# A change to a kernel

A Trainium2 kernel in Tile for eight cores. Each change is traced through the code before it is run; then its result is given, and at the end why.

## The inputs

From the reference program:

~~~python
kernel_name = 'mk_rec_standalone_d1_rec_r8_cb001e'
_drawn_inputs = setup_float32
def setup_float32(seed: int=0):
    np.random.seed(seed)
    _w = jnp.asarray
    def _rec_inputs():
        import jax
        import jax.numpy as jnp
        _rk = jax.random.key(0)
        r_inputs = -0.000849101 + 1.0004 * jax.random.normal(jax.random.fold_in(_rk, 1), (512, 39, 16), jnp.float32)
        return r_inputs
    r_inputs = _rec_inputs()
    def _L0_rec_setup():
        import jax, jax.numpy as jnp
        import numpy as np
        B, F0, D = (256, 39, 16)
        LAYER_SIZES = [128, 128, 128]
        key = jax.random.key(0)
        ks = jax.random.split(key, 1 + 2 * len(LAYER_SIZES))
        inputs = jax.random.normal(ks[0], (B, F0, D), dtype=jnp.float32)
        out = {'inputs': inputs}
        field_nums = [F0]
        for i, size in enumerate(LAYER_SIZES):
            fk = field_nums[-1]
            fan_in = F0 * fk
            scale = np.sqrt(2.0 / (fan_in + size)).astype(np.float32)
            out[f'w{i}'] = jax.random.normal(ks[1 + 2 * i], (F0, fk, size), dtype=jnp.float32) * scale
            out[f'b{i}'] = jnp.zeros((size,), dtype=jnp.float32)
            field_nums.append(size // 2)
        return out
    _L0_rec_all = _L0_rec_setup()
    _L0_rec_in = {k: v for k, v in _L0_rec_all.items() if k in ('w0', 'w1', 'w2', 'b0', 'b1', 'b2')}
    del _L0_rec_all
    return {'r_inputs': r_inputs, 'L0_rec_w0': _L0_rec_in['w0'], 'L0_rec_w1': _L0_rec_in['w1'], 'L0_rec_w2': _L0_rec_in['w2'], 'L0_rec_b0': _L0_rec_in['b0'], 'L0_rec_b1': _L0_rec_in['b1'], 'L0_rec_b2': _L0_rec_in['b2']}
def setup_float32(seed=0):
    import zlib
    import numpy as np
    out = dict(_drawn_inputs(seed))
    spreads = {'L0_rec_b0': (0.0, 0.1), 'L0_rec_b1': (0.0, 0.1), 'L0_rec_b2': (0.0, 0.1)}
    factors = {}
    for name, (base, spread) in spreads.items():
        noise = np.random.default_rng([zlib.crc32(name.encode()), seed]).standard_normal(out[name].shape)
        drawn = base * np.exp(spread * noise) if base else spread * noise
        out[name] = jnp.asarray(drawn.astype(out[name].dtype))
    for name, factor in factors.items():
        out[name] = (out[name] * factor).astype(out[name].dtype)
    return out
def setup_inputs():
    return {k: jnp.asarray(v).astype(jnp.bfloat16) for k, v in setup_float32(0).items()}
~~~

## The kernel

This version passes the check below.

~~~python
from contextlib import ExitStack
import concourse.bass as bass
import ml_dtypes
import numpy as np
from concourse import mybir
BF = mybir.dt.bfloat16
F32 = mybir.dt.float32
ALU = mybir.AluOpType
ACTF = mybir.ActivationFunctionType
AX = mybir.AxisListType
EQ = ALU.is_equal
BLOC = 64
NC = 4
NS = 12
NB = BLOC // NC
N = NB * 16
H = BLOC // 2
FIELDS = [list(range(a, a + 15, 2)) for a in (0, 1, 16, 17)] + [list(range(31, 39))]
XA, XB = 0, 2
def pair4(p, g):
    if p < 112:
        return 32 + p // 16, 2 * (p % 16) + g
    e, i = divmod(p - 112, 7)
    return 32 + i, 32 + (i + 2 * e + g) % 7
def input_shard_spec():
    return {"r_inputs": (("core_a", "core_b", "hbm"), None, None)}
def tables():
    tab, tab2 = np.zeros((39, 7, 128), np.float32), np.zeros((49, 5, 128), np.float32)
    for p in range(128):
        kl, h8 = divmod(p, 8)
        for g in range(2):
            tab[2 * kl + g, XA + g, p] = 1
        for t in range(5):
            tab[FIELDS[t][h8], XB + t, p] = t < 4 or h8 > 0
        for g in range(2 * (p < 126)):
            i, j = pair4(p, g)
            tab2[i, 0, p] = tab2[j, 1 + g, p] = 1
            if j >= 32:
                tab2[7 * (i - 32) + j - 32, 3 + g, p] = tab2[7 * (j - 32) + i - 32, 3 + g, p] = 1
    return [t.reshape(len(t), -1).astype(ml_dtypes.bfloat16) for t in (tab, tab2)]
def kernel(tc, ins, outs):
    nc = tc.nc
    x, out = ins["r_inputs"], outs[0]
    w0, w1, w2 = ins["L0_rec_w0"], ins["L0_rec_w1"], ins["L0_rec_w2"]
    bs = [ins["L0_rec_b0"], ins["L0_rec_b1"], ins["L0_rec_b2"]]
    t1, t2 = tables()
    tab_d = nc.inline_tensor(t1)
    tab2_d = nc.inline_tensor(t2)
    with tc.sbuf_pool(name="c", bufs=1) as cp, tc.sbuf_pool(name="zp", bufs=6) as zp, \
            tc.tile_pool(name="dr", bufs=1, space=bass.MemoryType.DRAM) as dr, \
            tc.tile_pool(name="pz", bufs=3, space=bass.MemoryType.PSUM) as pz, \
            tc.tile_pool(name="pb", bufs=4, space=bass.MemoryType.PSUM) as pb, \
            tc.tile_pool(name="ps", bufs=1, space=bass.MemoryType.PSUM) as ps, \
            tc.manual_schedule():
        xA = cp.tile([128, NB, 16], BF, name="xA")
        xB = cp.tile([128, NB, 16], BF, name="xB")
        tab = cp.tile([128, 7 * 128], BF, name="tab")
        tab2 = cp.tile([128, 5 * 128], BF, name="tab2")
        spr = cp.tile([128, 4, 16, 8], BF, name="spr")
        xs = dr.tile([42, H * 16], BF, name="xs")
        w0s = cp.tile([128, 5, 2, 128], BF, name="w0s")
        wT = cp.tile([128, 2, 128], BF, name="wT")
        w4p = [cp.tile([128, 2, 128], BF, name=f"w4p{i}") for i in range(2)]
        w0c = cp.tile([128, 3, 128], BF, name="w0c")
        w4 = cp.tile([128, 2, 128], BF, name="w4")
        bb = cp.tile([128, 3], BF, name="bb")
        bias = cp.tile([128, 3], F32, name="bias")
        wl = [cp.tile([128, 5, 4, 128], BF, name=f"wl{i}") for i in range(2)]
        xb = cp.tile([128, 2, 5, 2 * N], BF, name="xb")
        xa = cp.tile([128, 2, 2, 2 * N], BF, name="xa")
        y4 = cp.tile([128, 2, 2 * N], BF, name="y4")
        a4 = cp.tile([128, 2, 2, 2 * N], BF, name="a4")
        r = [cp.tile([128, BLOC, 16], BF, name=f"r{i}") for i in range(3)]
        xk = [cp.tile([128, 2, 4, 2 * N], BF, name=f"xk{i}") for i in range(2)]
        S = [cp.tile([128, 192], BF, name=f"S{i}") for i in range(3)]
        one = cp.tile([128, 1], BF, name="one")
        ident = cp.tile([128, 128], BF, name="ident")
        idm = cp.tile([128, 16, 8], BF, name="idm")
        mask = cp.tile([128, 1], F32, name="mask")
        pre = cp.tile([1, 1], BF, name="pre")
        idmf = idm[:].rearrange("p k h -> p (k h)")
        def cols(c):
            return slice(c * N, (c + 1) * N)
        def at(tile, s, c):
            return tile[:, c // 2, s, (c % 2) * N:(c % 2 + 1) * N]
        def fields(w, t):
            f = FIELDS[t]
            return w[f[0]:f[-1] + 1:f[1] - f[0]]
        def ldw0(eng, t):
            if t in (1, 3):
                eng.dma_start(out=w0s[:, t, 1], in_=fields(w0, t)[:, 1:32:2, :].rearrange("h k s -> k h s"))
            else:
                eng.dma_start(out=w0s[:, t].rearrange("p g s -> p (g s)"),
                              in_=fields(w0, t)[:, 0:32, :].rearrange("h (k g) s -> k h (g s)", g=2))
        def ldwT(eng, i):
            eng.dma_start(out=wT[:, i], in_=w0[1:32:2, 16 * i:16 * i + 15:2, :])
        def ldw(eng, i, t):
            eng.dma_start(out=wl[i][:, t].rearrange("p g s -> p (g s)"),
                          in_=fields((w1, w2)[i], t).rearrange("h (k g) s -> k h (g s)", g=4))
        lo, hi, both = slice(0, N), slice(N, 2 * N), slice(0, 2 * N)
        def zero_fill(eng, t):
            eng.memset(t.bitcast(F32), 0.0)
        def ldbias(eng, i):
            eng.dma_start(out=bb[:, i:i + 1], in_=bs[i][:].rearrange("(s o) -> s o", o=1))
        nc.vector.memset(one[:], 1.0)
        zero_fill(nc.gpsimd, xA[:].rearrange("p b d -> p (b d)"))
        zero_fill(nc.vector, tab[:])
        zero_fill(nc.vector, xB[:].rearrange("p b d -> p (b d)"))
        zero_fill(nc.vector, tab2[:])
        zero_fill(nc.vector, w0c[:].rearrange("p g s -> p (g s)"))
        nc.sync.dma_start(out=xA[0:39], in_=x[0:NB].rearrange("b h d -> h b d"))
        nc.sync.dma_start(out=tab[0:39], in_=tab_d[:, :])
        nc.sync.dma_start(out=tab2[0:49], in_=tab2_d[:, :])
        nc.sync.dma_start(out=xB[0:39], in_=x[NB:H].rearrange("b h d -> h b d"))
        ldw0(nc.sync, 0)
        nc.sync.dma_start(out=xs[0:39].rearrange("h (b d) -> h b d", d=16), in_=x[H:].rearrange("b h d -> h b d"))
        ldw0(nc.sync, 2)
        ldw0(nc.sync, 1)
        ldw0(nc.sync, 3)
        nc.sync.dma_start(out=xs[39:42].rearrange("h (b d) -> h b d", d=16), in_=x[H:, 32:35].rearrange("b h d -> h b d"))
        nc.gpsimd.dma_start(out=w4p[0][0:112].rearrange("p g s -> p (g s)"), in_=w0[32:39, 0:32, :].rearrange("i (m g) s -> i m (g s)", g=2))
        nc.gpsimd.affine_select(out=ident[:], in_=one[:].to_broadcast([128, 128]), pattern=[[-1, 128]], base=0,
                                channel_multiplier=1, compare_op=EQ, fill=0.0)
        for g in range(2):
            nc.gpsimd.dma_start(out=w4p[1][0:112, g], in_=w0[g:32:2, 32:39, :].rearrange("m i s -> i m s"))
        nc.gpsimd.dma_start(out=w0c[0:49, 1], in_=w0[32:39, 32:39, :])
        ldwT(nc.gpsimd, 0)
        ldwT(nc.gpsimd, 1)
        ldbias(nc.gpsimd, 0)
        for t in range(4):
            ldw(nc.gpsimd, 0, t)
        ldbias(nc.gpsimd, 1)
        ldbias(nc.gpsimd, 2)
        zero_fill(nc.vector, y4[96:128, 1])
        zero_fill(nc.vector, a4[96:128, 1].rearrange("p g n -> p (g n)"))
        for t in S:
            zero_fill(nc.vector, t[:])
        nc.scalar.activation(pre[:], one[0:1, :], ACTF.Relu)
        nc.scalar.copy(spr[:], ident[:].rearrange("p (k g) -> p g k", g=4)[:, :, 0:16].unsqueeze(3).to_broadcast([128, 4, 16, 8]))
        nc.vector.tensor_copy(idm[:, :, 1:8], ident[:].rearrange("p (k h) -> p k h", h=8)[:, :, 1:8])
        nc.vector.memset(idm[:, :, 0], 0.0)
        with nc.allow_low_precision("0/1"):
            nc.vector.tensor_reduce(mask[:], idmf, AX.X, ALU.max)
        def busy(n):
            pw = ps.tile([128, 512], F32, name="s")
            for _ in range(n):
                nc.tensor.matmul(pw[:], one[:].to_broadcast([128, 128]), one[:].to_broadcast([128, 512]), start=True, stop=True)
        busy(6)
        def rep(us, q, dst, copy, tab=tab):
            w = q.stop - q.start
            p = pb.tile([128, 512], F32, name="pb")
            for i, u in enumerate(us):
                nc.tensor.matmul(p[:, i * w:(i + 1) * w], tab[:, u:u + 128],
                                 (xB if q.start else xA)[:].rearrange("p b d -> p (b d)"), start=True, stop=True)
            copy(dst, p[:, 0:len(us) * w] if len(us) == 1 else p[:].rearrange("p (u n) -> p u n", u=len(us)))
        act, dve = nc.scalar.copy, nc.vector.tensor_copy
        def rep_xa(c, copy):
            rep((128 * XA, 128 * (XA + 1)), cols(c), at(xa, slice(0, 2), c), copy)
        def rep_xb(c, t, copy):
            rep((128 * (XB + t), 128 * (XB + t + 2)), cols(c), at(xb, slice(t, t + 3, 2), c), copy)
        def rep_x4(c, copy):
            rep((128 * (XB + 4),), cols(c), at(xb, 4, c), copy)
        def rep_y4(c, copy):
            rep((0,), cols(c), y4[:, c // 2, half(c)], copy, tab2)
        def rep_a4(c, copy):
            rep((128, 256), cols(c), at(a4, slice(0, 2), c), copy, tab2)
        def half(c):
            return slice((c % 2) * N, (c % 2 + 1) * N)
        def mult(eng, dst, a, b):
            eng.tensor_tensor(dst, a, b, op=ALU.mult)
        def prod0(p, q, part, eng):
            n = q.stop - q.start
            b, a = xb[:, p, :, q], xa[:, p, :, q]
            zt = zp.tile([128, 2, 2, n] if part == 0 else [128, 2, n], BF, name=f"z{min(part, 1)}_{n}")
            if part == 0:
                mult(eng, zt[:], b[:, 0:3:2].unsqueeze(2).to_broadcast([128, 2, 2, n]), a.unsqueeze(1).to_broadcast([128, 2, 2, n]))
                return [(w0s[:, 2 * i, g], zt[:, i, g]) for i in range(2) for g in range(2)]
            if part == 1:
                mult(eng, zt[:], b[:, 1:4:2], a[:, 1:2].to_broadcast([128, 2, n]))
                return [(w0s[:, 2 * i + 1, 1], zt[:, i]) for i in range(2)]
            mult(eng, zt[:], y4[:, p, q].unsqueeze(1).to_broadcast([128, 2, n]), a4[:, p, :, q])
            return [(w4[:, g], zt[:, g]) for g in range(2)]
        def prod(li, p, q, g0, ng, eng=None):
            n = q.stop - q.start
            t = slice(0, 4) if eng is None else slice(4, 5)
            nt = t.stop - t.start
            zt = zp.tile([128, ng, nt, n], BF, name=f"zt{ng}_{nt}_{n}")
            mult(eng or nc.vector, zt[:], xb[:, p, t, q].unsqueeze(1).to_broadcast([128, ng, nt, n]),
                 xk[li - 1][:, p, g0:g0 + ng, q].unsqueeze(2).to_broadcast([128, ng, nt, n]))
            return [(wl[li - 1][:, t.start + u, g0 + g], zt[:, g, u]) for g in range(ng) for u in range(nt)]
        def mm(z, pairs, first=False, last=False, q=slice(0, None)):
            for i, (w, m) in enumerate(pairs):
                nc.tensor.matmul(z, w, m[:, q], start=first and i == 0, stop=last and i == len(pairs) - 1)
        def relu(z, li, c, n=1):
            nc.scalar.activation(r[li][:, c * NB:(c + n) * NB].rearrange("p b d -> p (b d)"), z[:], ACTF.Relu, bias=bias[:, li:li + 1])
        def spread(li, c, gs=range(4), eng=nc.sync, n=1):
            q = half(c) if n == 1 else both
            for g in gs:
                eng.dma_start(out=xk[li][:, c // 2, g, q], in_=r[li][g:64:4, c * NB:(c + n) * NB].rearrange("p b d -> p (b d)").unsqueeze(1).to_broadcast([16, 8, n * N]))
        def zero():
            return pz.tile([128, N], F32, name="z")
        def dsum(li, c, b0=0):
            lo = 64 if li < 2 else 0
            q = slice(c * NB + b0, c * NB + NB)
            with nc.allow_low_precision("f32 sum of 16, rounded once to the output type"):
                nc.vector.tensor_reduce(S[li][lo:128, q], r[li][lo:128, q], AX.X, ALU.add)
        def asum(li, b):
            lo = 64 if li < 2 else 0
            with nc.allow_low_precision("f32 sum of 16, rounded once to the output type"):
                nc.scalar.activation(r[li][lo:, b], r[li][lo:, b], ACTF.Relu, accum_out=S[li][lo:, b:b + 1])
        def asums(n):
            for _ in range(n):
                asum(*sums.pop(0))
        def drop_spare(i):
            nc.scalar.activation(wl[i][:, 4], wl[i][:, 4], ACTF.Copy, scale=mask[:])
        sums = [(0, b) for b in range(NB, BLOC)] + [(1, b) for b in range(NB, 2 * NB)]
        def spread_pe(c, i, copy):
            p = pb.tile([128, 512], F32, name="pb")
            for g in range(2):
                nc.tensor.matmul(p[:, g * N:(g + 1) * N], spr[:, 2 * i + g].rearrange("p k h -> p (k h)"),
                                 r[0][:, c * NB:(c + 1) * NB].rearrange("p b d -> p (b d)"), start=True, stop=True)
            if i:
                copy(xk[0][:, c // 2, 2 * i:2 * i + 2, half(c)], p[:].rearrange("p (u n) -> p u n", u=2))
            return p
        rep_xb(0, 0, act)
        rep_xa(0, dve)
        rep_xb(0, 1, act)
        rep_y4(0, act)
        rep_a4(0, act)
        a0, a1, a2 = [prod0(0, lo, k, nc.vector) for k in range(3)]
        nc.vector.tensor_tensor(w0s[:, 0:3:2, 1], w0s[:, 0:3:2, 1], wT[:, 0:2], op=ALU.add)
        nc.vector.tensor_copy(bias[:, 0:1], bb[:, 0:1])
        p4 = pb.tile([128, 512], F32, name="pb")
        for i, (u, w) in enumerate(((ident[0:112], w4p[0][0:112]), (ident[0:112], w4p[1][0:112]), (tab2[:, 384:512], w0c[:, 1:3]), (tab2[:, 512:640], w0c[:, 0:2]))):
            nc.tensor.matmul(p4[:, 0:256], u, w.rearrange("p g s -> p (g s)"), start=i == 0, stop=i == 3)
        act(w4[:].rearrange("p g s -> p (g s)"), p4[:, 0:256])
        rep_xb(1, 0, act)
        z0 = zero()
        mm(z0[:], a0[0::2], first=True)
        rep_xa(1, act)
        rep_x4(0, dve)
        mm(z0[:], a2)
        mm(z0[:], a1)
        mm(z0[:], a0[1::2], last=True)
        relu(z0, 0, 0)
        rep_xb(1, 1, act)
        b0 = prod0(0, hi, 0, nc.vector)
        rep_y4(1, dve)
        b1 = prod0(0, hi, 1, nc.vector)
        z1 = zero()
        p = spread_pe(0, 0, act)
        act(xk[0][:, 0, 0, lo], p[:, lo])
        rep_a4(1, act)
        act(xk[0][:, 0, 1, lo], p[:, hi])
        mm(z1[:], b0, first=True)
        spread_pe(0, 1, act)
        rep_x4(1, act)
        nc.sync.dma_start(out=xa[:, 1].rearrange("p g n -> p (g n)"), in_=xs[0:32].rearrange("(k g) n -> k (g n)", g=2).unsqueeze(1).to_broadcast([16, 8, 4 * N]))
        for a in range(2):
            nc.sync.dma_start(out=xb[:, 1, 2 * a:2 * a + 2].rearrange("p g n -> p (g n)"), in_=xs[16 * a:16 * a + 16].rearrange("(h q) n -> h (q n)", q=2).unsqueeze(0).to_broadcast([16, 8, 4 * N]))
        v = xs[32:42]
        nc.sync.dma_start(out=y4[0:112, 1], in_=xs[32:39].unsqueeze(1).to_broadcast([7, 16, 2 * N]))
        nc.sync.dma_start(out=a4[0:112, 1].rearrange("p g n -> p (g n)"), in_=xs[0:32].rearrange("(m g) n -> m (g n)", g=2).unsqueeze(0).to_broadcast([7, 16, 4 * N]))
        nc.sync.dma_start(out=y4[112:126, 1], in_=xs[32:39].unsqueeze(0).to_broadcast([2, 7, 2 * N]))
        nc.sync.dma_start(out=a4[112:126, 1].rearrange("p g n -> p (g n)"), in_=bass.AP(v.tensor, v.offset, [[4 * N, 2], [2 * N, 7], [1, 4 * N]]))
        ldw(nc.sync, 0, 4)
        mm(z1[:], b1)
        e = [prod(1, 0, lo, 0, 1)]
        b2 = prod0(0, hi, 2, nc.vector)
        e += [prod(1, 0, lo, g, 1) for g in (1, 2, 3)]
        zA = zero()
        mm(zA[:], e[0][:3], first=True)
        mm(z1[:], b2, last=True)
        relu(z1, 0, 1)
        spread(0, 1)
        nc.sync.dma_start(out=xb[:, 1, 4], in_=xs[31:39].unsqueeze(0).to_broadcast([16, 8, 2 * N]))
        mm(zA[:], e[1][:3])
        mm(zA[:], e[2][:3])
        for w in e[:3]:
            mm(zA[:], w[3:])
        mm(zA[:], e[3])
        e4 = prod(1, 0, lo, 0, 2, nc.gpsimd)
        ldw(nc.gpsimd, 1, 2)
        asums(10)
        for c, q in ((2, lo), (3, hi)):
            k = [prod0(1, q, 0, nc.vector), prod0(1, q, 1, nc.gpsimd)]
            k.append(prod0(1, q, 2, nc.vector))
            if c == 3:
                nc.vector.tensor_copy(bias[:, 1:3], bb[:, 1:3])
                e4 += prod(1, 0, lo, 2, 2, nc.gpsimd)
                spread(0, 2, [3], nc.gpsimd)
            z = zero()
            for w in k:
                mm(z[:], w, first=w is k[0], last=w is k[2])
            relu(z, 0, c)
            spread(0, c, range(3 if c == 2 else 4))
            asums(6 if c == 2 else 3)
        mm(zA[:], e4, last=True)
        relu(zA, 1, 0)
        spread(1, 0, (0, 1))
        asums(9)
        sizes = (64, 32, 16, 16)
        mine = [cp.tile([k, 128], BF, name=f"mine{i}") for i, k in enumerate(sizes)]
        every = [cp.tile([k, 8, 128], BF, name=f"every{i}") for i, k in enumerate(sizes)]
        orow = out[:, :].rearrange("(r b) s -> b r s", r=8)
        stack = ExitStack()
        re = cp.tile([128, NB, 16], BF, name="re")
        Se = cp.tile([128, 16], BF, name="Se")
        def send(cc, i, tp, b0, n, c0):
            act(mine[i][:], tp[0:n, 0:128])
            sem = cc.sems[i]
            inc = cc.remote_dma_broadcast_einops(every[i][:], mine[i][:], remote_sem=sem, repeat="R p f -> S p R f")
            cc.wait_inc(sem, inc, acquire=[every[i][:]])
            nc.sync.dma_start(out=orow[b0:b0 + n, :, c0:c0 + 128], in_=every[i][:])
        def flip(li, b0, n, tp, c0):
            lo = 64 if li < 2 else 0
            nc.tensor.matmul(tp[:, c0:c0 + 128 - lo], S[li][:, b0:b0 + 128], ident[:, lo:128], start=True, stop=True)
        seq = [(1, 1), (1, 2), (1, 3), (2, 0), (2, 1), (2, 2), (2, 3)]
        dsums = [[(0, 0)], [], [(1, 0)], [(1, 2)], [(1, 3)], [(2, 0), (2, 1)], [(2, 2)]]
        for n, (li, c) in enumerate(seq):
            z = zero()
            if n < 6:
                w = []
                for g in (0, 2) if n < 3 else (0,):
                    w += prod(li, c // 2, half(c), g, 2 if n < 3 else 4, nc.gpsimd)
                if n < 2:
                    ldw(nc.gpsimd, 1, 3 + n)
            e = [prod(li, c // 2, half(c), g, k) for g, k in (((0, 1), (1, 1), (2, 1), (3, 1)) if n == 1 else ((0, 1), (1, 1), (2, 2)) if n == 4 else ((0, 2), (2, 2)))]
            for k in dsums[n]:
                dsum(*k)
            if n == 6:
                break
            if n == 3:
                e = [[(e[0] + e[1])[i] for i in (2, 3, 6, 7, 0, 4)], [(e[0] + e[1])[i] for i in (8, 10, 11, 12, 14, 15, 1, 5, 9, 13)]]
            mm(z[:], e[0], first=True)
            if n == 5:
                tp = ps.tile([128, 512], F32, name="s")
                flip(0, 0, 64, tp, 0)
                flip(1, 0, 64, tp, 64)
                cc = stack.enter_context(tc.collective(replica_groups=[list(range(8))], shared_outs=[e[:] for e in every], sems=4))
                send(cc, 0, tp, 0, 64, 0)
                w6 = prod(2, 1, hi, 0, 2, nc.gpsimd)
                mm(z[:], e[1][:6])
                e[1] = e[1][6:]
                tp = ps.tile([128, 512], F32, name="s")
                flip(2, 0, 32, tp, 0)
                send(cc, 1, tp, 0, 32, 128)
                w6 += prod(2, 1, hi, 2, 2, nc.gpsimd)
            for p in e[1:]:
                mm(z[:], p)
            mm(z[:], w, last=True)
            relu(z, li, c)
            if n == 0:
                spread(1, 0, (2, 3), n=2)
                ldw(nc.sync, 1, 0)
                spread(1, 1, [0])
                ldw(nc.sync, 1, 1)
                spread(1, 1, [1])
            elif li == 1:
                spread(1, c)
            if n in (0, 2):
                drop_spare(n // 2)
            asums((8, 12, 10, 6, 0, 0, 0)[n])
        def last_sum(z, b):
            y = re[:, b].rearrange("p b d -> p (b d)")
            if b.start:
                nc.scalar.activation(y, z, ACTF.Relu, bias=bias[:, 2:3])
            else:
                nc.vector.tensor_scalar(y, z, bias[:, 2:3], 0.0, op0=ALU.add, op1=ALU.max)
            with nc.allow_low_precision("f32 sum of 16, rounded once to the output type"):
                nc.vector.tensor_reduce(Se[:, b], re[:, b], AX.X, ALU.add)
        for b in (slice(0, NS), slice(NS, NB)):
            q = slice(16 * b.start, 16 * b.stop)
            z = zero()
            mm(z[:, q], e[0], first=True, q=q)
            mm(z[:, q], w6[:2], q=q)
            mm(z[:, q], e[1], q=q)
            if b.start == 0:
                tp = ps.tile([128, 512], F32, name="s")
                flip(2, 32, 16, tp, 0)
                send(cc, 2, tp, 32, 16, 128)
            mm(z[:, q], w6[2:], last=True, q=q)
            last_sum(z[:, q], b)
        tp = ps.tile([128, 512], F32, name="s")
        nc.tensor.matmul(tp[0:16, 0:128], Se[:], ident[:], start=True, stop=True)
        send(cc, 3, tp, 48, 16, 128)
        stack.close()
~~~

## The check

Each version is built for the chip and then run in the instruction-level simulator with its race detector on. The run must end, and the outputs must be finite and agree with the reference within bounds. A version can fail by a data race, a semaphore race, a deadlock, NaN or inf, wrong values, a read of memory that it has not written, or a refusal by the build. The simulator fills memory that was never written with NaN and refuses most reads of bytes that still belong to an earlier tile. Tile gives a tile its slot at its first write; tiles of one tag take their slots in the order in which the code first writes them, while other ready work may be reordered; a deadlock over slots is found when the kernel is built.

## Change 1, to the kernel above

~~~diff
--- before.py
+++ after.py
@@ -282,16 +282,20 @@
         e4 = prod(1, 0, lo, 0, 2, nc.gpsimd)
         ldw(nc.gpsimd, 1, 2)
         asums(10)
-        for c, q in ((2, lo), (3, hi)):
-            k = [prod0(1, q, 0, nc.vector), prod0(1, q, 1, nc.gpsimd)]
-            k.append(prod0(1, q, 2, nc.vector))
-            if c == 3:
-                nc.vector.tensor_copy(bias[:, 1:3], bb[:, 1:3])
-                e4 += prod(1, 0, lo, 2, 2, nc.gpsimd)
-                spread(0, 2, [3], nc.gpsimd)
+        k0, k1, k2 = [], [], []
+        for q in (lo, hi):
+            k0.append(prod0(1, q, 0, nc.vector))
+            k1.append(prod0(1, q, 1, nc.gpsimd))
+        for q in (lo, hi):
+            k2.append(prod0(1, q, 2, nc.vector))
+        nc.vector.tensor_copy(bias[:, 1:3], bb[:, 1:3])
+        e4 += prod(1, 0, lo, 2, 2, nc.gpsimd)
+        spread(0, 2, [3], nc.gpsimd)
+        for i, c in enumerate((2, 3)):
             z = zero()
-            for w in k:
-                mm(z[:], w, first=w is k[0], last=w is k[2])
+            mm(z[:], k0[i], first=True)
+            mm(z[:], k1[i])
+            mm(z[:], k2[i], last=True)
             relu(z, 0, c)
             spread(0, c, range(3 if c == 2 else 4))
             asums(6 if c == 2 else 3)
~~~

### Trace

1. The diff has one hunk, the loop over c = 2, 3. (a) The six `prod0(1, q, …)` calls leave the loop: parts 0 and 1 for `lo` and `hi` come first, then part 2 for both. They touch pool `zp`, tags `z0_256` and `z1_256`, and read half 1 of `xa`, `xb`, `y4` and `a4`. (b) `tensor_copy(bias[:, 1:3], …)` and `e4 += prod(1, 0, lo, 2, 2, nc.gpsimd)` move ahead of both chunks' matmuls. (c) `spread(0, 2, [3], nc.gpsimd)` moves with them; it reads `r[0]` and writes `xk[0]`. (d) The second loop keeps `zero()`, three `mm` calls, `relu`, `spread` and `asums`, indexed by i = 0, 1.

2. Slots for (a). N = 16·16 = 256. Tag `z0_256` is first written by a0, b0, k0[0], k0[1]: four tiles against bufs=6. Tag `z1_256` is written by a1, a2, b1, b2, k1[0], k1[1], k2[0], k2[1]: eight tiles. Does the seventh wait on something that itself waits for it? The seventh, k2[0], takes a freed slot, a1's or a2's. The readers of a1 are `mm(z0[:], a1)`, issued long before. The eighth takes the other of the two; a2's is freed by `mm(z0[:], a2)`. Neither depends on the moved code, so no slot cycle arises.

3. Operands of (a) and the pairing. k0[i], k1[i] and k2[i] each hold [128, 2, …, 256] products for pair 1, and i = 0 goes with `lo`, i = 1 with `hi`, matching c = 2, 3. The shapes handed to `mult` are unchanged. The first matmul of `k0[i]` has start set, and the last of `k2[i]` has stop set, as the pairs had inside the old loop.

4. Readers' data in (a). `xa[:, 1]`, `xb[:, 1, 0:4]`, `y4[:, 1]` and `a4[:, 1]` are filled by the DMAs out of `xs` issued before the moved products, with partitions 126 and 127 left from `zero_fill` on 96:128. Those DMAs cover both halves, 2N columns, so reading `hi` earlier only adds waits on the same writers. This closes.

5. PSUM for (d). Tag `z` has bufs=3. zA is open across the loop, and each trip takes one more. The two z tiles follow z0, z1, zA: the first takes z0's slot, already read by `relu(z0, 0, 0)`, the second takes z1's, read by `relu(z1, 0, 1)`. Each tile has its own bank, so the start of one group does not clear another's bits; the Trainium skill, "PSUM — Partial Sum Buffer", ties that clearing to the bank and the quadrants written.

6. (b): `bb[:, 1:3]` is written by `ldbias(nc.gpsimd, 1)` and `ldbias(nc.gpsimd, 2)` in the setup, and `bias[:, 1:3]` is first used by `relu(zA, 1, 0)`. The moved `prod(1, 0, lo, 2, 2, nc.gpsimd)` reads `xb[:, 0, 4, lo]`, written by `rep_x4(0, dve)`, and `xk[0][:, 0, 2:4, lo]`, written by `spread_pe(0, 1, act)`. Both precede it. Tag `zt2_1_256` holds two tiles at this point against six slots. This closes.

7. (c): which bytes of `r[0]` does the moved spread read, and who has written them? The line is `eng.dma_start(out=xk[li][:, c // 2, g, q], in_=r[li][g:64:4, c * NB:(c + n) * NB]…)`. With li = 0, c = 2, g = 3, n = 1 it reads partitions 3, 7, …, 63 and batch columns 32 to 47, and writes `xk[0][:, 1, 3, 0:256]`.

8. Writers of `r[0]` ahead of that line: `relu(z0, 0, 0)` writes columns 0 to 15. `relu(z1, 0, 1)` writes columns 16 to 31. `asums(10)` pops (0, 16) to (0, 25) and rewrites `r[0][64:, b]` in place, on the upper partitions only. No memset of `r` exists: the `zero_fill` calls cover xA, tab, xB, tab2, w0c, parts of y4 and a4, and S.

9. Could `r[0]` columns 32 to 47 be filled by another path? Only `relu(z, 0, c)` with c = 2 writes them, and it now stands inside the second loop, after the spread. In the old loop the spread ran under `if c == 3`, one trip after `relu(z, 0, 2)`. The dependence tracking follows the order in which the code accesses the tile, so the later relu becomes a write that waits for this read; it does not become the producer. Every schedule therefore reads before the write.

10. Is the read repaired later? In the second loop, trip c = 2 runs `spread(0, 2, range(3))`, covering g = 0, 1, 2. Trip c = 3 runs `range(4)` into `half(3)`, the other half. So `xk[0][:, 1, 3, lo]` keeps what the early DMA copied, and `seq` entry (1, 2) multiplies it in `prod(1, 1, lo, …)`. The tile `r0` sits in pool `cp` with bufs=1 under its own name, so its bytes were never written by the kernel; the simulator holds NaN there.

11. The remainder: `asums(6)` in trip c = 2 takes (0, 26) to (0, 31), already written, and `asums(3)` in trip c = 3 takes (0, 32) to (0, 34), after `relu(z, 0, 2)`. These stay in order.

12. Weighing: slots, banks, pairing and the moved bias and `e4` close. The moved gpsimd spread does not: its source is unwritten on every schedule. The first event is that DMA reading never-written bytes of `r[0]`. The forecast is a failure by a read of unwritten memory, with NaN as the alternative report of the same fault.

Verdict before the run: it reads memory that it has not written, or goes out of bounds (chance of passing: 2 in 100).

### Result

The version read memory that it had not written, or went out of bounds.

~~~text
concourse.bass_interp.WorkerFailure: Worker process crashed during simulation: 1 (exit code 1), 2 (exit code 1), 3 (exit code 1), 4 (exit code 1), 5 (exit code 1), 6 (exit code 1), 7 (exit code 1), 8 (exit code 1)
Worker 1 raised RuntimeError: Attempt to read data for sbuf tensor r0_135 (id: 25) accessed memory that's uninitialized
(The other workers' errors are in this exception's `raised`, and on stderr.)
~~~

## Trying a fix

Steps 7 to 9 found it. The message's r0_135 is `r[0]`; all eight workers failed, and worker 1's printed read fits the hoisted `spread(0, 2, [3], nc.gpsimd)`. A repair must issue that read after `relu(z, 0, 2)`, for example at the start of trip c = 3.

~~~diff
--- before.py
+++ after.py
@@ -291,6 +291,7 @@
         nc.vector.tensor_copy(bias[:, 1:3], bb[:, 1:3])
         e4 += prod(1, 0, lo, 2, 2, nc.gpsimd)
-        spread(0, 2, [3], nc.gpsimd)
         for i, c in enumerate((2, 3)):
+            if c == 3:
+                spread(0, 2, [3], nc.gpsimd)
             z = zero()
             mm(z[:], k0[i], first=True)
~~~

The spread now follows the relu that writes columns 32 to 47 of `r[0]`, so it waits for that data. Its Pool queue already holds the k1 products and the `e4` product, none of which needs the spread, so no cycle forms. `z1_256` takes eight tiles over six slots, and the two reused ones belong to z0's finished products. The hoisted products stay hoisted. A second hidden fault is the small remaining risk. Chance of passing: 95 in 100.

The patched version passed the check.

The run confirms that `r[0]` columns 32 to 47 now have a writer ahead of the copy, and the check found no second fault; the patched version was not run on a chip. The patch cures the fault with a real data dependence. It gives up only the early place of this one copy; the regrouped products, the `bias` copy and the `e4` line stay moved. The end of trip c = 2 would serve as well.

## Why change 1 failed

Tile takes dependences from the order in which the code accesses a tile, so a writer that stands later becomes a write that waits for the read and never supplies its data. The rule comes from the settled behaviour of the tools and the code. Before the change the `if c == 3:` arm protected the copy: it ran one trip after `relu(z, 0, 2)`. A chip would be harmed (not run): the DMA would copy whatever SBUF held into `xk[0]`, and the second layer would multiply it.

The trace in hindsight. Steps 7 to 10 decided it and hold: the moved spread's columns 32 to 47, the list of writers of `r[0]`, and the missing later rewrite of g = 3. The first result was the uninitialized read; NaN, the alternative report of step 12, did not come first. The slot and bank closings of steps 2 and 5 are supported by the patched version, which keeps all the regrouped products and passed. Its pass also supports step 6, since the moved `bias` and `e4` lines stayed where the change put them.

To carry over. When a read is moved out of a loop, list the writers of exactly the slice it reads and check that every writer whose data it needs precedes the new place in code order, since Tile turns a writer issued later into a write that waits for the read.
